# A change to a kernel

A Trainium2 kernel in raw Bass. Each change is traced through the code before it is run; then its result is given, and at the end why.

## The inputs

From the reference program:

~~~python
kernel_name = 'mk_prb_d2_jaxref_r8_c2f5c0'
~~~

The reference program's inputs, by name, type and shape:

~~~text
L0_attn_x: float32 [4, 512, 256]
L0_attn_wq: float32 [256, 256]
L0_attn_bq: float32 [256]
L0_attn_wk: float32 [256, 256]
L0_attn_bk: float32 [256]
L0_attn_wv: float32 [256, 256]
L0_attn_bv: float32 [256]
L0_attn_wo: float32 [256, 256]
L0_attn_bo: float32 [256]
L0_ffn_router_weight: float32 [32, 256]
L0_ffn_e_bias: float32 [32]
L0_ffn_Wg: float32 [32, 176, 256]
L0_ffn_Wu: float32 [32, 176, 256]
L0_ffn_Wd: float32 [32, 256, 176]
L0_ffn_sWg: float32 [352, 256]
L0_ffn_sWu: float32 [352, 256]
L0_ffn_sWd: float32 [256, 352]
L1_attn_Wq: float32 [16, 256]
L1_attn_Wk: float32 [16, 256]
L1_attn_Wog: float32 [256, 256]
L1_attn_Wig: float32 [256, 256]
L1_attn_g_weight: float32 [256]
L1_ffn_gate_weight: float32 [8, 256]
L1_ffn_gate_w: float32 [8, 176, 256]
L1_ffn_up_w: float32 [8, 176, 256]
L1_ffn_down_w: float32 [8, 256, 176]
L1_ffn_sh_gate_w: float32 [352, 256]
L1_ffn_sh_up_w: float32 [352, 256]
L1_ffn_sh_down_w: float32 [256, 352]
~~~

## The kernel

This version passes the check below. Parts that the changes do not touch are left out, as marked.

~~~python
from contextlib import ExitStack
import numpy as np
import concourse.bass as bass
from concourse import mybir
F32 = mybir.dt.float32
F32R = mybir.dt.float32r
I32 = mybir.dt.int32
U32 = mybir.dt.uint32
ALU = mybir.AluOpType
ACT = mybir.ActivationFunctionType
AX_X = mybir.AxisListType.X
P = 128
D = 256
KD = D // P
BATCH, SEQ = 4, 512
T = BATCH * SEQ
BLK = 512
NBLK = T // BLK
NT = T // P
HT = NT // 2
HEAD = 16
NH = P // HEAD
LN_EPS = 1e-5
TINY = 1e-8
E0, G0, F0 = 32, 8, 176
TOPG0, TOPK0, SCALE0 = 4, 8, 2.5
E1, G1, F1 = 8, 4, 176
TOPG1, TOPK1 = 2, 2
SHARED = 2 * F0
SC = 3
FH = F0 // 2
PAIRS = HT * P * TOPK0
NB = PAIRS // P + E0 - 1
SLOTS = NB * P
ALL_BLOCKS = 2 * NB
XB_RING, WD_RING, YB_RING, YK_RING = 4, 3, 3, 6
# ... lines 37 to 42 stand in the diff
TILES1 = -(-(E1 * F1 + SHARED) // P)
KC1 = 2 * E1 + 1
UNITS1 = 4 * TILES1
CH = 32
NCH = SEQ // CH
GLA_SCALE = float(HEAD) ** -0.5
QUARTERS = 4
C_ID, C_HEADS, C_CAUSAL, C_NEGL, C_START = 0, P, 2 * P, 3 * P, 4 * P
C_TRI = C_START + SEQ
C_EPS = C_TRI + G1 * G1
C_HSEL = C_EPS + 1
C_THR = C_HSEL + NH
C_PIDX = C_THR + HT
C_ALL = C_PIDX + 1
V_BQ, V_GW, V_ROUTE0 = 0, 2, 4
V_ROUTE1 = V_ROUTE0 + KD * E0
V_ALL = V_ROUTE1 + KD * E1
R_BKV, R_BO, R_EB = 0, 2 * D, 3 * D
R_ALL = R_EB + E0
KVW = P + 2
SW = P + NH
STD_AT, WIDTH_AT, LOGITS_AT, ROUTE_AT = 0, 2, 6, 7
COMB_AT = ROUTE_AT + 6
KQ_AT = 9
DECAY_AT = 12
CHUNKS_AT = 18
MEAN_AT = CHUNKS_AT + NCH
OUT_AT = MEAN_AT + NBLK
LAST_STEP = OUT_AT + 3 * NBLK
COMBINE0_AT = NB + 8
PREP0_AT = COMBINE0_AT + SCATTERS
COMBINE1 = 5
PREP1_AT = -(-SCATTERS // COMBINE1)
SPLIT1_AT = NB + 72
SLOT_SUMS_AT = (2, 9)
EXPERT_ROW_AT = (12, 14)
def needed(n):
    return n > 0
def build(nc, x_nat, w_attn, sh_gu, sh_dn, wgu0, wdn0, vecs, rows, consts, w_gla, moe1, expand1, out_t):
    with ExitStack() as ctx:
        def sem(name):
            return ctx.enter_context(nc.semaphore(name))
        def f(ap):
            return ap.bitcast(F32)
        banks = ctx.enter_context(nc.psum_tensor("banks", [P, 8, BLK], F32))
        bank = [banks[:, i, :] for i in range(8)]
        def region(start, limit):
            cursor = [start]
            def at(name, shape, dt=F32):
                size = 4
                for n in shape[1:]:
                    size *= n
                t = nc.alloc_sbuf_tensor_at(name, shape, dt, offset=cursor[0])
                cursor[0] += -(-size // 32) * 32
                assert cursor[0] <= limit, (name, cursor[0], limit)
                return t
            return at
        BASE, END = 4224, 229368 // 32 * 32
        XN_AT = BASE
        ACC_AT = XN_AT + 16384
        TOK_AT = ACC_AT + 16384
        W_AT = TOK_AT + 16384
        HI_AT = W_AT + E0 * EXPERT_BYTES
        SP_AT = HI_AT + 2 * 16384
        WD_AT = SP_AT + 14080
        YK_AT = WD_AT + WD_RING * 2 * D * 4
        SMALL_AT = YK_AT + YK_RING * D * 4
        main = region(XN_AT, SP_AT)
        xn = main("xn", [P, KD, T])
        acc = main("acc", [P, NT, D])
        tok = main("tok", [P, NT, D])
        wgu = main("wgu", [P, E0, KD, 2 * F0])
        xn_hi = main("xn_hi", [P, KD, T], F32R)
        xn_lo = main("xn_lo", [P, KD, T], F32R)
        small = region(SMALL_AT, END)
        cst = small("cst", [P, C_ALL])
        vec = small("vec", [P, V_ALL])
        row = small("row", [P, R_ALL])
        mean_w = small("mean_w", [P, P])
        ones = small("ones", [P, P])
# ... lines 123 to 125 left out
        slot_idx = small("slot_idx", [P, NT, TOPK0], U32)
        wk = small("wk", [P, NT, TOPK0])
# ... lines 128 to 143 left out
        yb = own("yb", [P, YB_RING, D])
# ... lines 145 to 147 left out
        w0 = early("w0", [P, KD, 4 * D])
        shw = early("shw", [P, KD, 2 * SHARED])
        shd = early("shd", [P, SC, D])
        kv = early("kv", [P, 2, 4, 4, KVW])
        kvx = early("kvx", [P, 4, D])
        qf = early("qf", [P, 2, 2, BLK])
        qx = early("qx", [P, 2, BLK])
        state = early("state", [P, 2, SW])
        inv = early("inv", [P, 2, NH])
        a_nat = early("a_nat", [P, 4, D])
        at_ = early("a_turned", [P, KD, BLK])
        wk_eq = early("wk_eq", [P, HT, TOPK0, E0])
        score = early("score", [P, NT, E0])
        pick = early("pick", [P, NT, E0])
        rep = early("rep", [P, NT, E0])
        group = early("group", [P, NT, G0])
        rank = early("rank", [P, NT, G0])
        top = early("top", [P, NT, 8])
        tot = early("tot", [P, NT, 1])
        mask = early("mask", [P, 2, E0, HT])
        upto = early("upto", [P, E0, HT])
        slot = early("slot", [P, 2, HT, E0])
        n_blocks = early("n_blocks", [P, 2, E0])
        ends = early("ends", [P, 2, E0])
        bases = early("bases", [P, 2, E0])
        is_end = early("is_end", [P, 2, E0])
        e_col = early("e_col", [P, 2, 1])
        top_slot = early("top_slot", [P, NT, TOPK0])
        beside = region(SP_AT, WD_AT)
        sh_s = beside("sh_s", [P, 2, SHARED])
        sh_h = beside("sh_h", [P, 2, SHARED])
        sh_t = beside("sh_t", [P, 2, SC, P])
        pairs_ = beside("pairs_", [P, 2, 2, HT, G0, 2])
        over = beside("over", [P, E0, HT])
        reset = beside("reset", [P, E0, HT])
        zeros = region(YK_AT, SMALL_AT)("zeros", [P, FILL_ROWS * D])
        late = region(W_AT, HI_AT)
        w_raw = late("w_raw", [P, 2, 3 * D])
        e_raw = late("e_raw", [P, 2, P])
        e_sel = late("e_sel", [P, 2, P], F32R)
        w_gu_hi = late("w_gu_hi", [P, 2, 2 * D], F32R)
        w_gu_lo = late("w_gu_lo", [P, 2, 2 * D], F32R)
        w_dn_hi = late("w_dn_hi", [P, 2, D], F32R)
        w_dn_lo = late("w_dn_lo", [P, 2, D], F32R)
        gate = late("gate", [P, 2, BLK])
        h_hi = late("h_hi", [P, 2, BLK], F32R)
        h_lo = late("h_lo", [P, 2, BLK], F32R)
        kq_at = W_AT + 32768
        kq = region(kq_at, HI_AT)
        kq_hi = kq("kq_hi", [P, KD, 2, BATCH, P], F32R)
        kq_lo = kq("kq_lo", [P, KD, 2, BATCH, P], F32R)
        gla = region(kq_at, HI_AT)
        q_bd = gla("q_bd", [P, NCH, BATCH, CH])
        k_bd = gla("k_bd", [P, NCH, BATCH, CH])
        e_bd = gla("e_bd", [P, NCH, BATCH, CH])
        og_hi = gla("og_hi", [P, KD, 2 * D], F32R)
        og_lo = gla("og_lo", [P, KD, 2 * D], F32R)
        rec_q = gla("rec_q", [P, SEQ])
        rec_k = gla("rec_k", [P, SEQ])
        run = gla("run", [P, SEQ])
        x_chunk = gla("x_chunk", [P, 2, KD, BATCH, CH])
        sc = gla("sc", [P, 2, P])
        ke = gla("ke", [P, 2, P])
        v_nat = gla("v_nat", [P, 2, D])
        s_st = gla("s_st", [P, 2, D])
        a_hi = gla("a_hi", [P, KD, 2, BLK], F32R)
        free_sp = region(SP_AT, WD_AT)
        a_lo = free_sp("a_lo", [P, KD, 2, BLK], F32R)
        std = free_sp("std", [P, 2, BLK])
        w1_raw = region(WD_AT, YK_AT)("w1_raw", [P, KD, 2 * HEAD + 2 * D])
        og_gate = w1_raw[:].rearrange("p k n -> p (k n)")[:, 0:KD * BLK].rearrange("p (k n) -> p k n", k=KD)
        turned = region(TOK_AT, W_AT)("turned", [P, QUARTERS, 2, D])
        free_tok = region(TOK_AT, W_AT)
        square = free_tok("square", [P, 2, KD, BLK])
        comb_t = free_tok("comb_t", [KC1, T], F32R)
        xg = [nc.dram_tensor(f"xg{h}", (SLOTS, D), F32).ap() for h in range(2)]
        yg = [nc.dram_tensor(f"yg{h}", (SLOTS, D), F32).ap() for h in range(2)]
        x_in = [sem(f"x_in{c}") for c in range(NBLK)]
        const_in = sem("const_in")
        rows_in = sem("rows_in")
# ... lines 228 to 235 stand in the diff
        yk_in = [sem(f"yk_in{s}") for s in range(YK_RING)]
        gla_in = sem("gla_in")
        raw_in = [sem(f"raw_in{b}") for b in range(2)]
        stored = sem("stored")
        const_made = sem("const_made")
        zeros_made = sem("zeros_made")
        bo_added = sem("bo_added")
        var_done = sem("var_done")
        std_done = sem("std_done")
        nat_normed = sem("nat_normed")
        width_tp = sem("width_tp")
        normed = sem("normed")
        logits_done = sem("logits_done")
        score_done = sem("score_done")
        upto_done = sem("upto_done")
        slot_mm = sem("slot_mm")
        slots_done = sem("slots_done")
        expert_done = sem("expert_done")
        table_mm = sem("table_mm")
        table_done = sem("table_done")
        wk_done = sem("wk_done")
        sh_gate_mm = sem("sh_gate_mm")
        sh_up_mm = sem("sh_up_mm")
        sh_silu = sem("sh_silu")
        sh_hid = sem("sh_hid")
        sh_tp = sem("sh_tp")
        sh_turned = sem("sh_turned")
        sh_dn_mm = sem("sh_dn_mm")
        sh_added = sem("sh_added")
        kv_mm = sem("kv_mm")
        kv_biased = sem("kv_biased")
        kv_min = sem("kv_min")
        kv_exped = sem("kv_exped")
        kv_full = sem("kv_full")
        q_mm = sem("q_mm")
        q_biased = sem("q_biased")
        q_min = sem("q_min")
        q_exped = sem("q_exped")
        q_full = sem("q_full")
        state_mm = sem("state_mm")
        state_masked = sem("state_masked")
        ratio_mm = sem("ratio_mm")
        attn_nat = sem("attn_nat")
        attn_tp = sem("attn_tp")
        attn_turned = sem("attn_turned")
        projected = sem("projected")
        attn_added = sem("attn_added")
        x_tp = sem("x_tp")
        xt_done = sem("xt_done")
        gu_mm = sem("gu_mm")
        sg_done = sem("sg_done")
        hid_done = sem("hid_done")
        ht_tp = sem("ht_tp")
        ht_done = sem("ht_done")
        d_mm = sem("d_mm")
        y_done = sem("y_done")
        combined = sem("combined")
        var1_done = sem("var1_done")
        std1_done = sem("std1_done")
        nat1_normed = sem("nat1_normed")
        width1_tp = sem("width1_tp")
        normed1 = sem("normed1")
        acc_tp = sem("acc_tp")
        acc_turned = sem("acc_turned")
        norm_hi = sem("norm_hi")
        norm_lo = sem("norm_lo")
        logits1_done = sem("logits1_done")
        score1_done = sem("score1_done")
        softmax_exp = sem("softmax_exp")
        comb_done = sem("comb_done")
        comb_tp = sem("comb_tp")
        comb_t_done = sem("comb_t_done")
        gu_hi_done = sem("gu_hi_done")
        gu_lo_done = sem("gu_lo_done")
        dn_hi_done = sem("dn_hi_done")
        dn_lo_done = sem("dn_lo_done")
        cw_mm = sem("cw_mm")
        gate_mm = sem("gate_mm")
        up_mm = sem("up_mm")
        down_mm = sem("down_mm")
        silu_done = sem("silu_done")
        weighted = sem("weighted")
        hid1_done = sem("hid1_done")
        h_hi_done = sem("h_hi_done")
        h_lo_done = sem("h_lo_done")
        acc_read = sem("acc_read")
        gla_split = sem("gla_split")
        gla_kq_mm = sem("gla_kq_mm")
        gla_act = sem("gla_act")
        gla_ready = sem("gla_ready")
        decays_done = sem("decays_done")
        bd_clear = sem("bd_clear")
        rms_used = sem("rms_used")
        chunk_in = sem("chunk_in")
        v_tp = sem("v_tp")
        v_done = sem("v_done")
        sc_mm = sem("sc_mm")
        sc_done = sem("sc_done")
        upd_mm = sem("upd_mm")
        s_done = sem("s_done")
        o_mm = sem("o_mm")
        o_done = sem("o_done")
        o_hi_done = sem("o_hi_done")
        o_lo_done = sem("o_lo_done")
        osq_done = sem("osq_done")
        ms_mm = sem("ms_mm")
        rms_std = sem("rms_std")
        diag_done = sem("diag_done")
        spread_mm = sem("spread_mm")
        y_added = sem("y_added")
        go_mm = sem("go_mm")
        go_silu = sem("go_silu")
        y1_done = sem("y1_done")
        chain = sem("chain")
        pool_chain = sem("pool_chain")
        state_clear = sem("state_clear")
# ... lines 352 to 359 stand in the diff
        def _(sp):
            def tokens_in(c):
                sp.dma_start(acc[:, 4 * c:4 * c + 4, :], x_nat[blk(c), :].rearrange("(j p) d -> p j d", p=P))\
# ... lines 363 to 370 stand in the diff
            tokens_in(0)
            sp.dma_start(cst[:], consts).then_inc(const_in, 16)
            tokens_in(1)
            sp.dma_start(vec[:], vecs).then_inc(rows_in, 16)
            sp.dma_start(row[:], rows.partition_broadcast(P)).then_inc(rows_in, 16)
            sp.dma_start(shw[:], sh_gu).then_inc(shared_in, 16)
            tokens_in(2)
            tokens_in(3)
            sp.dma_start(shd[:], sh_dn).then_inc(shared_in, 16)
            sp.wait_ge(zeros_made, 1)
            fill(0)
            sp.dma_start(w0[:], w_attn).then_inc(w0_in, 16)
            experts_in(0)
            fill(1)
# ... lines 385 to 396 stand in the diff
            def down_weights(g):
                h, b = divmod(g, NB)
                e = sp.value_load(table[0:1, h, b:b + 1], min_val=0, max_val=E0 - 1)
                if needed(g - WD_RING + 1):
                    sp.wait_ge(d_mm, g - WD_RING + 1)
                sp.dma_start(wd[:, g % WD_RING].rearrange("p a n -> p (a n)"),
                             wdn0[bass.ds(e, 1), :, :].rearrange("a p n -> p (a n)"))\
                    .then_inc(wd_in[g % WD_RING], 16)
            def block_out(g):
                h, b = divmod(g, NB)
                sp.wait_ge(y_done, g + 1)
                sp.dma_start(yg[h][b * P:(b + 1) * P, :], yb[:, g % YB_RING, :]).then_inc(y_st[g % YB_RING], 16)
            def load_tile(n, m):
                sp.dma_start(w_raw[:, n % 2, :], moe1[m]).then_inc(raw_in[n % 2], 16)
                sp.dma_start(e_raw[0:KC1, n % 2, :], expand1[m]).then_inc(raw_in[n % 2], 16)
            for g in range(4):
# ... lines 413 to 418 stand in the diff
                if g + 2 < ALL_BLOCKS:
# ... lines 420 to 425 stand in the diff
                    load_tile(1, 1)
            block_out(ALL_BLOCKS - 1)
            sp.wait_ge(d_mm, ALL_BLOCKS)
            sp.dma_start(w1_raw[:], w_gla).then_inc(gla_in, 16)
            for n in range(2, 2 * TILES1):
                sp.wait_ge(dn_lo_done, n - 1)
                sp.wait_ge(gu_lo_done, n - 1)
                load_tile(n, n % TILES1)
            for c in range(NBLK):
                sp.wait_ge(y_added, c + 1)
                sp.dma_start(out_t[:, 4 * c:4 * c + 4].rearrange("p t k n -> p (t k n)"),
                             acc[:, 4 * c:4 * c + 4, :].rearrange("p t n -> p (t n)")).then_inc(stored, 16)
            sp.wait_ge(stored, 16 * NBLK)
        @block.gpsimd
        def _(pool):
            v = nc.gpsimd
            v.memset(zeros[:], 0.0).then_inc(zeros_made, 1)
            v.memset(mean_w[:], 1.0 / D)
            v.memset(ones[:], 1.0)
            v.memset(over[:], 1.0)
            v.memset(reset[:], 1.0).then_inc(pool_chain, 1)
            pool.wait_ge(pool_chain, 1)
            v.memset(reset[:, :, 0:1], 0.0).then_inc(const_made, 1)
            v.memset(kv[:, :, :, :, P:KVW], 1.0).then_inc(const_made, 1)
            pool.wait_ge(rows_in, 32)
            for c in range(NBLK):
                pool.wait_ge(nat_normed, c + 1)
                x = acc[:, 4 * c:4 * c + 4, :]
                v.tensor_tensor(x, x, row[:, R_BO:R_BO + D].unsqueeze(1).to_broadcast([P, 4, D]), ALU.add)\
# ... lines 455 to 468 stand in the diff
                    if n >= YK_RING:
                        pool.wait_ge(combined, n - YK_RING + 1)
                    pool.indirect_dma_start(yk[:, n % YK_RING, :], None, yg[h],
                                            bass.IndirectOffsetOnAxis(ap=slot_idx[:, t, k:k + 1], axis=0))\
                        .then_inc(yk_in[n % YK_RING], 16)
            def norm_parts(h):
                for q in range(QUARTERS):
                    n = QUARTERS * h + q + 1
                    cols = slice((8 * h + 2 * q) * P, (8 * h + 2 * q + 2) * P)
                    pool.wait_ge(normed1, n)
                    v.tensor_copy(xn_hi[:, :, cols], xn[:, :, cols]).then_inc(norm_hi, 1)
                    pool.wait_ge(norm_hi, n)
                    v.tensor_tensor(xn_lo[:, :, cols], xn[:, :, cols], f(xn_hi[:, :, cols]),
                                    ALU.subtract).then_inc(norm_lo, 1)
            outputs_in(0)
            norm_parts(0)
            outputs_in(1)
            pool.wait_ge(gu_mm, ALL_BLOCKS)
            v.memset(f(kq_hi[:]), 0.0)
            v.memset(f(kq_lo[:]), 0.0)
            v.memset(e_bd[:], 0.0).then_inc(pool_chain, 1)
            pool.wait_ge(gla_in, 16)
            v.tensor_copy(og_hi[:], w1_raw[:, :, 2 * HEAD:]).then_inc(pool_chain, 1)
            pool.wait_ge(pool_chain, 3)
            raw = w1_raw[:, :, 0:2 * HEAD].rearrange("p k (w h) -> p k w h", w=2)
            for b in range(BATCH):
                part = (slice(None), slice(None), slice(None), b, slice(32 * b, 32 * b + HEAD))
                v.tensor_copy(kq_hi[part], raw).then_inc(pool_chain, 1)
            v.tensor_tensor(og_lo[:], w1_raw[:, :, 2 * HEAD:], f(og_hi[:]), ALU.subtract).then_inc(gla_split, 1)
            pool.wait_ge(pool_chain, 3 + BATCH)
            for b in range(BATCH):
                part = (slice(None), slice(None), slice(None), b, slice(32 * b, 32 * b + HEAD))
                v.tensor_tensor(kq_lo[part], raw, f(kq_hi[part]), ALU.subtract).then_inc(gla_split, 1)
            norm_parts(1)
            pool.wait_ge(gla_kq_mm, 2)
            v.memset(q_bd[:], 0.0)
            v.memset(k_bd[:], 0.0).then_inc(bd_clear, 1)
            def chunk_values(i):
                if i >= 2:
                    pool.wait_ge(v_tp, i - 1)
                v.tensor_copy(x_chunk[:, i % 2], xn[:].rearrange("p k (b c s) -> p c k b s", b=BATCH, s=CH)[:, i])\
                    .then_inc(chunk_in, 1)
            chunk_values(0)
            chunk_values(1)
            v.memset(s_st[:, 0, :], 0.0).then_inc(state_clear, 1)
            for i in range(2, NCH):
                chunk_values(i)
            for c in range(NBLK + 1):
                if c < NBLK:
                    pool.wait_ge(o_hi_done, c + 1)
                    if c >= 2:
                        pool.wait_ge(go_mm, 2 * (c - 1))
                    v.tensor_tensor(a_lo[:, :, c % 2, :], xn[:, :, blk(c)], f(a_hi[:, :, c % 2, :]),
                                    ALU.subtract).then_inc(o_lo_done, 1)
                if c >= 1:
                    b = c - 1
                    pool.wait_ge(y1_done, c)
                    pool.wait_ge(acc_read, 4 if b < 2 else 8)
                    x = acc[:, 4 * b:4 * b + 4, :].rearrange("p t (k n) -> p k t n", k=KD)
                    v.tensor_tensor(x, x, xn[:, :, blk(b)].rearrange("p k (t n) -> p k t n", n=P),
                                    ALU.add).then_inc(y_added, 1)
        @block.tensor
        def _(pe):
            eye = cst[:, C_ID:C_ID + P]
            everything = slice(None)
            def to_width(c, k):
                pe.wait_ge(nat_normed, c + 1)
                if c >= 1:
                    pe.wait_ge(normed, 2 * c + k - 1)
                for j in range(4):
                    mm = pe.transpose(bank[6 + k][:, j * P:(j + 1) * P],
                                      tok[:, 4 * c + j, k * P:(k + 1) * P], eye)
                mm.then_inc(width_tp, 1)
            def logits0(h):
                pe.wait_ge(rows_in, 32)
                pe.wait_ge(normed, 4 * h + 4)
                for t in range(HT):
                    for k in range(KD):
                        mm = pe.matmul(bank[7][:, t * E0:(t + 1) * E0],
                                       xn[:, k, (HT * h + t) * P:(HT * h + t + 1) * P],
# ... lines 549 to 563 left out
            def expert_row(h):
                pe.wait_ge(expert_done, h + 1)
                pe.matmul(bank[7][0:1, 3 * P:3 * P + NB], e_col[:, h, :], cst[:, C_ID:C_ID + NB],
# ... lines 567 to 605 left out
            for t in range(NT):
# ... lines 607 to 618 left out
                if t in SLOT_SUMS_AT:
                    slot_sums(SLOT_SUMS_AT.index(t))
                if t in EXPERT_ROW_AT:
                    expert_row(EXPERT_ROW_AT.index(t))
# ... lines 623 to 692 left out
            def block_up(g, k):
                h, b = divmod(g, NB)
                if k == 0:
# ... lines 696 to 699 left out
                    for c, (first, _) in enumerate(W_CHUNKS):
# ... lines 701 to 951 left out
        def _(act):
# ... lines 953 to 1035 left out
            def block_result(g):
                act.wait_ge(d_mm, g + 1)
                if g >= YB_RING:
                    act.wait_ge(y_st[g % YB_RING], 16 * (g // YB_RING))
                v.copy(yb[:, g % YB_RING, :], bank[7][:, 0:D]).then_inc(y_done, 1)
# ... lines 1041 to 1166 left out
        def _(dve):
# ... lines 1168 to 1187 left out
            def norm_apply(c):
                dve.wait_ge(std_done, c + 1)
                link(v.reciprocal(rstd[:, 4 * c:4 * c + 4], rstd[:, 4 * c:4 * c + 4]))
                for t in range(4 * c, 4 * c + 4):
                    last = normalise(t, tok[:, t, :])
# ... lines 1193 to 1274 left out
            def expert_table(h):
                dve.wait_ge(table_mm, h + 1)
                v.tensor_copy(table[0:1, h, 0:NB], bank[7][0:1, 3 * P:3 * P + NB]).then_inc(table_done, 1)
            def slot_weights(h):
                tiles = slice(HT * h, HT * h + HT)
                shape = [P, HT, TOPK0, E0]
# ... lines 1281 to 1414 left out
            def combine0(n):
                t, k = divmod(n, TOPK0)
# ... lines 1417 to 1422 left out
                if k == TOPK0 - 1:
# ... lines 1424 to 1594 left out
            def beside_unit(u, end):
                if end == 1:
                    for n in range(COMBINE1 * u, min(COMBINE1 * (u + 1), SCATTERS)):
                        combine0(SCATTERS + n)
# ... lines 1599 to 1629 left out
            for g in range(ALL_BLOCKS):
# ... lines 1631 to 1633 left out
                if 0 <= g - COMBINE0_AT < SCATTERS:
# ... lines 1635 to 1645 left out
def _constants():
    c = np.zeros((P, C_ALL), np.float32)
# ... lines 1648 to 1661 left out
def _selectors(tiles, experts, width):
    e = np.zeros((2 * experts + 1, tiles * P), np.float32)
# ... lines 1664 to 1670 left out
def _feature_tiles(tiles, gates, ups, downs, sg, su, sd):
    def rows(w, s):
        a = np.zeros((tiles * P, D), np.float32)
# ... lines 1674 to 1682 left out
def _shared_down(w):
    out = np.zeros((P, SC, D), np.float32)
# ... lines 1685 to 1688 left out
def kernel(**inputs):
# ... lines 1690 to 1692 left out
    vecs = np.zeros((P, V_ALL), np.float32)
# ... lines 1694 to 1725 left out
~~~

## The check

Each version is built for the chip and then run in the instruction-level simulator with its race detector on. The run must end, and the outputs must be finite and agree with the reference within bounds. A version can fail by a data race, a semaphore race, a deadlock, NaN or inf, wrong values, a read of memory that it has not written, or a refusal by the build. The simulator fills memory that was never written with NaN and refuses most reads of bytes that still belong to an earlier tile. The race detector takes semaphore waits and drains, with what follows from them, as order. Queue order serves between TensorE's matmuls and transposes, except in the row-tile case below; on another engine it does not order a compute instruction's write after an earlier compute instruction's read, whatever the distance. It also counts as data races, when nothing orders them, two engines on one PSUM bank and 32-partition quadrant, reads included; two matmuls from different row tiles of one tiling mode into one bank and quadrant; and two Pool instructions in which different Q7 cores both read or both write the same 16 partitions, the cores being counted from each operand's start partition. A wait on an engine's compute instruction covers its earlier compute instructions. Most reads of SBUF or PSUM bytes last written under another tensor's name are refused, padding included.

## Change 1, to the kernel above

~~~diff
--- before.py
+++ after.py
@@ -37,6 +37,7 @@
 FILL_ROWS = 5
 FILLS = SLOTS // (P * FILL_ROWS)
 SCATTERS = HT * TOPK0
+FILL_DEPTH, SCATTER_DEPTH = 2, 4
 W_EARLY = 13
 W_CHUNKS = ((0, W_EARLY), (W_EARLY, 19), (19, 26), (26, E0))
 EXPERT_BYTES = KD * 2 * F0 * 4
@@ -228,8 +229,8 @@
         shared_in = sem("shared_in")
         w0_in = sem("w0_in")
         w_in = [sem(f"w_in{c}") for c in range(len(W_CHUNKS))]
-        fill_in = [sem(f"fill_in{h}") for h in range(2)]
-        scat_in = [sem(f"scat_in{h}") for h in range(2)]
+        fill_in = [sem(f"fill_in{s}") for s in range(FILL_DEPTH)]
+        scat_in = [sem(f"scat_in{s}") for s in range(SCATTER_DEPTH)]
         xb_in = [sem(f"xb_in{s}") for s in range(XB_RING)]
         wd_in = [sem(f"wd_in{s}") for s in range(WD_RING)]
         y_st = [sem(f"y_st{s}") for s in range(YB_RING)]
@@ -352,8 +353,8 @@
         block = ctx.enter_context(nc.Block())
         def blk(c):
             return slice(c * BLK, (c + 1) * BLK)
-        def stores_before(n, s):
-            return len(range(s, n, YB_RING))
+        def of_ring(n, s, size):
+            return len(range(s, n, size))
         def whole(ap):
             return ap.rearrange("p a n -> p (a n)")
         @block.sync
@@ -363,8 +364,11 @@
                     .then_inc(x_in[c], 16)
             def fill(h):
                 rows_ = xg[h].rearrange("(n p r) d -> n p (r d)", p=P, r=FILL_ROWS)
-                for n in range(FILLS):
-                    sp.dma_start(rows_[n], zeros[:]).then_inc(fill_in[h], 16)
+                for n in range(FILLS * h, FILLS * (h + 1)):
+                    s = n % FILL_DEPTH
+                    if n >= FILL_DEPTH:
+                        sp.wait_ge(fill_in[s], 16 * (n // FILL_DEPTH))
+                    sp.dma_start(rows_[n - FILLS * h], zeros[:]).then_inc(fill_in[s], 16)
             def experts_in(c):
                 first, last = W_CHUNKS[c]
                 sp.dma_start(wgu[:, first:last], wgu0[:, first:last]).then_inc(w_in[c], 16)
@@ -385,12 +389,11 @@
             sp.wait_ge(attn_added, NT)
             sp.wait_ge(wk_done, 2)
             sp.wait_ge(table_done, 2)
-            for c in range(1, len(W_CHUNKS)):
-                experts_in(c)
             def block_rows(g):
                 h, b = divmod(g, NB)
                 if b == 0:
-                    sp.wait_ge(scat_in[h], 16 * SCATTERS)
+                    for s in range(SCATTER_DEPTH):
+                        sp.wait_ge(scat_in[s], 16 * of_ring(SCATTERS * (h + 1), s, SCATTER_DEPTH))
                 if needed(g - XB_RING + 1):
                     sp.wait_ge(x_tp, g - XB_RING + 1)
                 sp.dma_start(xb[:, g % XB_RING, :], xg[h][b * P:(b + 1) * P, :]).then_inc(xb_in[g % XB_RING], 16)
@@ -413,6 +416,7 @@
                 block_rows(g)
             for g in range(2):
                 down_weights(g)
+            experts_in(1)
             for g in range(ALL_BLOCKS):
                 if g >= 1:
                     block_out(g - 1)
@@ -420,6 +424,8 @@
                     down_weights(g + 2)
                 if g + 4 < ALL_BLOCKS:
                     block_rows(g + 4)
+                if g in (4, 10):
+                    experts_in(2 + (4, 10).index(g))
                 if g == SPLIT1_AT - 4:
                     sp.wait_ge(gu_mm, NB + 64)
                     load_tile(0, 0)
@@ -455,14 +461,19 @@
                     .then_inc(bo_added, 1)
             for h in range(2):
                 pool.wait_ge(slots_done, h + 1)
-                pool.wait_ge(fill_in[h], 16 * FILLS)
+                for s in range(FILL_DEPTH):
+                    pool.wait_ge(fill_in[s], 16 * of_ring(FILLS * (h + 1), s, FILL_DEPTH))
                 for t in range(HT * h, HT * h + HT):
                     for k in range(TOPK0):
+                        n = TOPK0 * t + k
+                        s = n % SCATTER_DEPTH
+                        if n >= SCATTER_DEPTH:
+                            pool.wait_ge(scat_in[s], 16 * (n // SCATTER_DEPTH))
                         pool.indirect_dma_start(xg[h], bass.IndirectOffsetOnAxis(ap=slot_idx[:, t, k:k + 1], axis=0),
-                                                tok[:, t, :], None).then_inc(scat_in[h], 16)
+                                                tok[:, t, :], None).then_inc(scat_in[s], 16)
             def outputs_in(h):
                 for s in range(YB_RING):
-                    pool.wait_ge(y_st[s], 16 * stores_before(NB * (h + 1), s))
+                    pool.wait_ge(y_st[s], 16 * of_ring(NB * (h + 1), s, YB_RING))
                 for i in range(SCATTERS):
                     n = SCATTERS * h + i
                     t, k = HT * h + i // TOPK0, i % TOPK0
~~~

### Trace

1. Hunks in order.
 - Constants: `FILL_DEPTH, SCATTER_DEPTH = 2, 4`.
 - Semaphores: `fill_in` becomes 2 ring slots and `scat_in` 4, where both were indexed by half.
 - Helper: `stores_before(n, s)` becomes `of_ring(n, s, size)`.
 - `fill`: n runs over both halves, with a ring wait before each DMA from `zeros` to `xg[h]`.
 - Expert chunks 1 to 3 leave their place after `table_done`.
 - `block_rows`: the wait at b = 0 covers four `scat_in` slots.
 - `experts_in(1)` follows the first `down_weights`; chunks 2 and 3 go at g = 4 and 10.
 - Pool: fill waits per slot, a ring wait per scatter, and `of_ring` in `outputs_in`.

2. Sizes. HT = 8, TOPK0 = 8, PAIRS = 8192, NB = 64 + 31 = 95, SLOTS = 12160. FILLS = 12160 / 640 = 19, SCATTERS = 64, ALL_BLOCKS = 190. No SBUF tensor changes. Two semaphores are added to about 150 listed ones; the Trainium skill gives 256 per NeuronCore.

3. Fill ring: does each wait ask for a value that already issued DMAs supply? `sp.wait_ge(fill_in[s], 16 * (n // FILL_DEPTH))`.
 - n = 0 and 1 do not wait.
 - n = 2, slot 0, waits for 16, from n = 0.
 - n = 18, slot 0, waits for 144, from nine fills (0 to 16).
 - n = 19, the first of half 1, slot 1, waits for 144, from 1, 3, ..., 17.
 - n = 37, slot 1, waits for 288, from 18 fills.
 Each wait equals the whole earlier count on its slot, so only one DMA per slot is in flight. The destination row `rows_[n - FILLS * h]` runs 0 to 18 in each half, as before.

4. Pool on the fills: can half 1 meet half 0's wait? For h = 0 the targets are `of_ring(19, 0, 2)` = 10 and `of_ring(19, 1, 2)` = 9, so 160 and 144. Fill 19 is issued only after slot 1 reaches 144, and fill 20 only after slot 0 reaches 160. No half 1 increment can therefore stand in for one of half 0. For h = 1 the targets are 19 each, 304, the final count. This matches the skill's DMA warning that two DMAs in flight on one semaphore can meet a wait early; here one per slot is in flight.

5. `zeros` shares its start `YK_AT` with the gather ring. Could a gather into `yk` overwrite `zeros` while a fill reads it? Pool waits 304 on both slots in the scatter loop for h = 1, before `outputs_in(0)` issues any gather. All 38 fills have landed by then. `fill(0)` still comes after `zeros_made`, so the first read is of written bytes.

6. Scatter ring. n = 8t + k, slot n % 4.
 - n = 0 to 3 do not wait; n = 4 waits slot 0 for 16.
 - n = 63, slot 3, waits for 240, from 15 scatters (3 to 59).
 - n = 64, first of half 1, slot 0, waits for 256, from 16.
 - n = 127, slot 3, waits for 496, from 31.
 Pool waits only for its own earlier DMAs, whose data and indices are ready by `slots_done`. No circle arises.

7. SP side: `of_ring(64, s, 4)` = 16, so 256 on each slot before block 0. `of_ring(128, s, 4)` = 32, so 512 on each before block 95. Scatter 64 is issued only after slot 0 reaches 256, and likewise for 65 to 67, so half 1 cannot meet half 0's wait early. The reads of `xg[h]` stay behind every scatter of that half. Later reuse of `tok` by `turned`, `square` and `comb_t` still has the block 95 wait behind all 128 scatters; the waits on those writers are left out, but the fact that wait carries is the same as with one semaphore of 1024.

8. `outputs_in`: `of_ring(NB * (h + 1), s, YB_RING)` has the old arithmetic. For h = 0, 95 blocks over 3 slots are 32, 32, 31. ACT's copy for block 95, slot 2, waits 16 * (95 // 3) = 496 = 16 * 31, which agrees. The old name `stores_before` has its one printed use replaced.

9. Expert chunks, write side. Bytes from expert 13 on start at 13 * 2816 = 36608 into the weight region, where early tensors may lie. Does the move lose a wait? `attn_added` NT, `wk_done` 2 and `table_done` 2 still precede them on SP; the DMAs only come later. The write-after-read order is the old one or stronger.

10. Expert chunks, read side: could PE reach a chunk before its DMA, or wait for one that SP issues only after PE's own progress? PE has `for c, (first, _) in enumerate(W_CHUNKS):` inside `if k == 0`. The body and lines 696 to 699 are left out. The loop takes `first`, the starting expert, which a wait for all chunks at block 0 would not need; the printed form fits a wait tied to `first`, at 0, 13, 19 and 26. That reading cannot be confirmed from the printed lines.

11. SP's progress under that reading. `experts_in(1)` follows `block_rows` 0 to 3 and `down_weights` 0 and 1, which need only scatters and the table; none needs PE's ring.
 - At g = 4: `block_out(3)` needs `y_done` 4, `down_weights(6)` needs `d_mm` 4, `block_rows(8)` needs `x_tp` 5; then chunk 2 goes out.
 - At g = 10: `y_done` 10, `d_mm` 10, `x_tp` 11; then chunk 3.
 Blocks up to 10 need only chunk 0 if waits fall at block 13, 19 and 26, so SP reaches both points without chunks 2 or 3. A PE that works a block or two ahead is still below 19 and 26. If PE waited for every chunk at block 0, SP would hang at `block_out(0)`; no printed line shows that.

12. A read not covered by the wait? The PE wait lines are untouched and name the same `w_in[c]`, each incremented once to 16. Whatever order they gave a read after its chunk DMA does not depend on when SP issues it.

13. Later overlays: `load_tile(0, 0)` writes the region's start at g = 163 after `gu_mm` 159. Those bytes belong to chunk 0, loaded before. `kq_hi`, at byte 32768, is cleared after `gu_mm` 190. All four chunks are long issued and, by PE's waits, landed.

14. Weighing. The ring counts close exactly at the first, middle and last trips. The riskiest new access is the late `experts_in(2)` and `experts_in(3)`, ordered for PE by its `w_in[c]` waits and reached by SP after only 4 and 10 finished blocks. The remaining doubt is the unseen wait body, with a hang as its failure. The forecast is a pass.

Verdict before the run: it passes the check (chance of passing: 82 in 100).

### Result

The version passed the check. It also gave the right result on a Trainium2 chip.

## Why change 1 passed

A near version failed with a semaphore race:

~~~text
SemaphoreRace: SP (I-166) waits for semaphore $112 fill_in0 >= 16, which can be met by SP (I-163) (incremented it to 16) and also by SP (I-164) (incremented it to 32): on hardware the wait may pass after either.
~~~

From that version to this one (the hunks that bear on the fault; one other is left out):

~~~diff
--- before.py
+++ after.py
@@ -38,5 +38,5 @@
 FILLS = SLOTS // (P * FILL_ROWS)
 SCATTERS = HT * TOPK0
-FILL_DEPTH, SCATTER_DEPTH = 2, 6
+FILL_DEPTH, SCATTER_DEPTH = 2, 4
 W_EARLY = 13
 W_CHUNKS = ((0, W_EARLY), (W_EARLY, 19), (19, 26), (26, E0))
@@ -230,6 +230,6 @@
         w0_in = sem("w0_in")
         w_in = [sem(f"w_in{c}") for c in range(len(W_CHUNKS))]
-        fill_in = [sem(f"fill_in{h}") for h in range(2)]
-        scat_in = [sem(f"scat_in{h}") for h in range(2)]
+        fill_in = [sem(f"fill_in{s}") for s in range(FILL_DEPTH)]
+        scat_in = [sem(f"scat_in{s}") for s in range(SCATTER_DEPTH)]
         xb_in = [sem(f"xb_in{s}") for s in range(XB_RING)]
         wd_in = [sem(f"wd_in{s}") for s in range(WD_RING)]
@@ -365,8 +365,9 @@
             def fill(h):
                 rows_ = xg[h].rearrange("(n p r) d -> n p (r d)", p=P, r=FILL_ROWS)
-                for n in range(FILLS):
+                for n in range(FILLS * h, FILLS * (h + 1)):
+                    s = n % FILL_DEPTH
                     if n >= FILL_DEPTH:
-                        sp.wait_ge(fill_in[h], 16 * (n - FILL_DEPTH + 1))
-                    sp.dma_start(rows_[n], zeros[:]).then_inc(fill_in[h], 16)
+                        sp.wait_ge(fill_in[s], 16 * (n // FILL_DEPTH))
+                    sp.dma_start(rows_[n - FILLS * h], zeros[:]).then_inc(fill_in[s], 16)
             def experts_in(c):
                 first, last = W_CHUNKS[c]
@@ -392,5 +393,6 @@
                 h, b = divmod(g, NB)
                 if b == 0:
-                    sp.wait_ge(scat_in[h], 16 * SCATTERS)
+                    for s in range(SCATTER_DEPTH):
+                        sp.wait_ge(scat_in[s], 16 * of_ring(SCATTERS * (h + 1), s, SCATTER_DEPTH))
                 if needed(g - XB_RING + 1):
                     sp.wait_ge(x_tp, g - XB_RING + 1)
@@ -460,15 +462,17 @@
             for h in range(2):
                 pool.wait_ge(slots_done, h + 1)
-                pool.wait_ge(fill_in[h], 16 * FILLS)
+                for s in range(FILL_DEPTH):
+                    pool.wait_ge(fill_in[s], 16 * of_ring(FILLS * (h + 1), s, FILL_DEPTH))
                 for t in range(HT * h, HT * h + HT):
                     for k in range(TOPK0):
-                        n = TOPK0 * (t - HT * h) + k
+                        n = TOPK0 * t + k
+                        s = n % SCATTER_DEPTH
                         if n >= SCATTER_DEPTH:
-                            pool.wait_ge(scat_in[h], 16 * (n - SCATTER_DEPTH + 1))
+                            pool.wait_ge(scat_in[s], 16 * (n // SCATTER_DEPTH))
                         pool.indirect_dma_start(xg[h], bass.IndirectOffsetOnAxis(ap=slot_idx[:, t, k:k + 1], axis=0),
-                                                tok[:, t, :], None).then_inc(scat_in[h], 16)
+                                                tok[:, t, :], None).then_inc(scat_in[s], 16)
             def outputs_in(h):
                 for s in range(YB_RING):
-                    pool.wait_ge(y_st[s], 16 * stores_before(NB * (h + 1), s))
+                    pool.wait_ge(y_st[s], 16 * of_ring(NB * (h + 1), s, YB_RING))
                 for i in range(SCATTERS):
                     n = SCATTERS * h + i
~~~

The place most exposed is the fill and scatter throttle: a DMA may be issued only after an earlier one has landed. In this version `sp.wait_ge(fill_in[s], 16 * (n // FILL_DEPTH))` waits on the slot's own semaphore for everything issued on it so far: n = 2 waits slot 0 for 16, which only fill 0 can supply. The scatters follow the same form with four slots, and each later fill or scatter on a slot is issued behind that slot's wait, so the consumers' totals (160 and 144, then 304 each; 256, then 512 each) have one meaning.

The near version kept one `fill_in[h]` for the half and waited `16 * (n - FILL_DEPTH + 1)`. At n = 2 that is 16 with two fills in flight. The message says this: the wait for `fill_in0 >= 16` can be met by I-163 or by I-164, likely fills 0 and 1. The rule comes from the message, and the Trainium skill's DMA page supports it: two DMAs in flight must not share a semaphore on which a wait asks for less than their full sum, because their increments mix. The kernel before the change had 19 fills on one semaphore and passed, since its one wait asked for all of them. The near version's scatter wait, `16 * (n - SCATTER_DEPTH + 1)`, has the same shape; the message names only the fill.

The moved expert loads also ran to the end, with right values on the chip.

The trace in hindsight. Steps 3, 4, 6 and 7 decided it: each slot holds one DMA in flight, and the targets 144, 288, 160, 304, 240, 496, 256 and 512 recount correctly. Step 4 names the very rule behind the near version's failure. Steps 10 to 12 rested on left-out lines: the body of PE's loop over `W_CHUNKS` is not printed, and the wait per chunk was inferred from `first`. The pass settles the open doubt about a hang there, and the race detector found no uncovered read in that run; which block waits for which chunk remains unseen. Step 7's remark on reuse of `tok` also leaned on unseen waits.

To carry over. When a change limits the DMAs in flight by semaphore waits, check that each wait asks for the whole count issued on its semaphore, save increments ordered after the wait or after the increments it counts, one semaphore per slot in flight, and that the consumers' totals are recounted per slot.
